# A change to a kernel

A Trainium2 kernel in Tile. Each change is traced through the code before it is run; then its result is given, and at the end why.

## The inputs

The reference program's inputs, by name, type and shape:

~~~text
x: float32 [16, 1024, 128]
adj: int32 [1024, 1024]
L0_gnn_Wq: float32 [128, 128]
L0_gnn_Wk: float32 [128, 128]
L0_gnn_Wv: float32 [128, 128]
L0_gnn_Wo: float32 [128, 128]
L0_gnn_bo: float32 [128]
L0_gnn_ln1_g: float32 [128]
L0_gnn_ln1_b: float32 [128]
L0_gnn_W1: float32 [128, 256]
L0_gnn_b1: float32 [256]
L0_gnn_W2: float32 [256, 128]
L0_gnn_b2: float32 [128]
L0_gnn_ln2_g: float32 [128]
L0_gnn_ln2_b: float32 [128]
L1_gnn_Wq: float32 [128, 128]
L1_gnn_Wk: float32 [128, 128]
L1_gnn_Wv: float32 [128, 128]
L1_gnn_Wo: float32 [128, 128]
L1_gnn_bo: float32 [128]
L1_gnn_ln1_g: float32 [128]
L1_gnn_ln1_b: float32 [128]
L1_gnn_W1: float32 [128, 256]
L1_gnn_b1: float32 [256]
L1_gnn_W2: float32 [256, 128]
L1_gnn_b2: float32 [128]
L1_gnn_ln2_g: float32 [128]
L1_gnn_ln2_b: float32 [128]
L2_gnn_Wq: float32 [128, 128]
L2_gnn_Wk: float32 [128, 128]
L2_gnn_Wv: float32 [128, 128]
L2_gnn_Wo: float32 [128, 128]
L2_gnn_bo: float32 [128]
L2_gnn_ln1_g: float32 [128]
L2_gnn_ln1_b: float32 [128]
L2_gnn_W1: float32 [128, 256]
L2_gnn_b1: float32 [256]
L2_gnn_W2: float32 [256, 128]
L2_gnn_b2: float32 [128]
L2_gnn_ln2_g: float32 [128]
L2_gnn_ln2_b: float32 [128]
L3_gnn_W: float32 [128, 128]
L3_gnn_a_src: float32 [128]
L3_gnn_a_dst: float32 [128]
L3_gnn_ln_gamma: float32 [128]
L3_gnn_ln_beta: float32 [128]
~~~

## The kernel

This version passes the check below. Parts that the changes do not touch are left out, as marked.

~~~python
from collections import deque
from contextlib import ExitStack
import concourse.bass as bass
import concourse.tile as tile
from concourse import mybir
from concourse.masks import make_identity
from concourse._compat import with_exitstack
F32 = mybir.dt.float32
# ... lines 9 to 15 stand in the diff
AX = mybir.AxisListType
P = 128
H = 8
HD = 16
G = 2
J = 4
SLOT = 32
EPS = 1e-5
MASKED = -1e30
FLOOR = -1e29
NEG_SLOPE = 0.2
# ... lines 27 to 34 stand in the diff
LAYER = ["Wq", "Wk", "Wv", "Wo", "bo", "ln1_g", "ln1_b", "W1", "b1", "W2", "b2", "ln2_g", "ln2_b"]
LAST = ["W", "a_src", "a_dst", "ln_gamma", "ln_beta"]
def rows_of(v, n=P):
    return bass.AP(tensor=v.tensor, offset=v.offset, ap=[[0, n], [1, v.shape[0]]])
def gnn_stack(tc: tile.TileContext, a: dict, out: bass.AP):
    nc = tc.nc
    with tc.tile_pool(name="flag", bufs=1) as fp:
        flag = fp.tile([1, 1], I32, name="flag")
        fast_path(tc, a, out, flag)
# ... lines 44 to 75 stand in the diff
    mv = work.tile([P, NT, 2], F32, tag="mv", name="mv", bufs=2)
    rs = work.tile([P, NT], F32, tag="rs", name="rs", bufs=2)
    for t in range(NT):
        nc.vector.bn_stats(st[:, t, :], r[:, t, :])
    for t in range(NT):
        nc.vector.bn_aggr(mv[:, t, :], st[:, t, :])
    nc.vector.tensor_scalar(rs, mv[:, :, 1], EPS, None, op0=OP.add)
    nc.gpsimd.tensor_tensor(rs, rs, half_neg, OP.pow)
    for t in range(NT):
        nc.vector.tensor_scalar(r[:, t, :], r[:, t, :], mv[:, t, 0:1], rs[:, t:t + 1],
                                op0=OP.subtract, op1=OP.mult)
    nc.gpsimd.tensor_mul(r, r, gain[:, None, :].to_broadcast([P, NT, D]))
    nc.gpsimd.tensor_add(r, r, bias[:, None, :].to_broadcast([P, NT, D]))
@with_exitstack
def fast_path(ctx: ExitStack, tc: tile.TileContext, a: dict, out: bass.AP, flag):
    nc = tc.nc
    x_dram, adj = a["x"], a["adj"]
    B, N, D = x_dram.shape
    NT = N // P
    NH = N // 512
    L = 3
    FF = a["L0_gnn_W1"].shape[1]
    NF = FF // P
    const = ctx.enter_context(tc.tile_pool(name="const", bufs=1))
    work = ctx.enter_context(tc.tile_pool(name="work", bufs=1))
    psum = ctx.enter_context(tc.tile_pool(name="psum", bufs=1, space=bass.MemoryType.PSUM))
    def slot(dtype=F32):
# ... lines 103 to 110 stand in the diff
        t = work.tile([P, NT, D], F32, tag="x", name="x", bufs=TILES["x"])
# ... lines 112 to 118 stand in the diff
        return run
    identf = const.tile([P, P], F32)
    make_identity(nc, identf)
    identb = const.tile([P, P], BF16)
    nc.vector.tensor_copy(identb, identf)
    half_neg = const.tile([P, NT], F32)
# ... lines 125 to 198 stand in the diff
        return v[:, None, :].to_broadcast([P, n, D])
# ... lines 200 to 208 stand in the diff
        return (x, work.tile([P, NT, 6], F32, tag="st", name="st", bufs=4),
                work.tile([P, NT, 2], F32, tag="mv", name="mv", bufs=4))
    def stats(n, ts):
        z, st, mv = n
        for t in range(ts.start, ts.stop):
            nc.vector.bn_stats(st[:, t, :], z[:, t, :])
        for t in range(ts.start, ts.stop):
            nc.vector.bn_aggr(mv[:, t, :], st[:, t, :])
    def add_and_stats(n):
        def out(ts, ps):
            with soon():
                nc.vector.tensor_add(n[0][:, ts, :], v3(ps), n[0][:, ts, :])
            stats(n, ts)
        return out
    def normalise(n, ts):
        z, _, mv = n
        m, v = mv[:, ts, 0], mv[:, ts, 1]
        nc.gpsimd.tensor_scalar(m, m, -1.0, None, op0=OP.mult)
        nc.gpsimd.tensor_scalar(v, v, EPS, None, op0=OP.add)
        nc.gpsimd.tensor_tensor(v, v, half_neg[:, ts], OP.pow)
# ... lines 229 to 236 stand in the diff
            nc.vector.tensor_reduce(chk[:, k, checks[0]:checks[0] + 1].bitcast(I32), r.bitcast(I32), AX.X, op)
        checks[0] += 1
    def proj_tasks(m):
        b, l = blocks[m]
        w = W[l]
        s = {}
# ... lines 243 to 256 stand in the diff
        def split(n, h):
            def run():
                if h == 0:
                    state[n, m] = [work.tile([P, N], F32R, tag="hl", name=i, bufs=4) for i in ("hi", "lo")]
# ... lines 261 to 267 stand in the diff
            return run
        def v(h):
            def out(ts, ps):
# ... lines 271 to 279 stand in the diff
                t = work.tile([P, N], F32R, tag=n, name=n, bufs=4)
                r0 = (g * J + 2 * pp) * HD
                for i, part in enumerate(order):
                    nc.sync.dma_start(t[i:P:4, :].bitcast(F32), state[n, m][part][r0:r0 + 2 * HD, :].bitcast(F32))
                state[n, g, pp] = t
    def score_step(step):
        m, g, qh, kt = step
        e = e_tile()
        q0 = qh * 512
        for pp in range(2):
            q, k = state["Wq", g, pp], state["Wk", g, pp]
            ps = slot()
            for r in range(2):
                nc.tensor.matmul(ps[:, r * 512:(r + 1) * 512], k[64 * r:64 * r + 64, kt * P:(kt + 1) * P],
                                 q[64 * r:64 * r + 64, q0:q0 + 512], start=True, stop=True)
            ev = e[:, 2 * pp:2 * pp + 2, :]
            psv = ps.rearrange("p (r q) -> p r q", q=512)
            on_pool = pp == 0 and kt not in BOTH_ON_DVE
            m = (mask01 if on_pool else mask_add)[:, kt, q0:q0 + 512][:, None, :].to_broadcast([P, 2, 512])
            if on_pool:
                nc.scalar.activation(ev, psv, AF.Exp, scale=HD ** -0.5)
                nc.gpsimd.tensor_mul(ev, ev, m)
            else:
                nc.vector.tensor_add(ev, psv, m)
                nc.scalar.activation(ev, ev, AF.Exp, scale=HD ** -0.5)
        return e
# ... lines 306 to 312 stand in the diff
            if g == 0 and qh == 0:
                state["A"] = work.tile([P, 2, 16, G, HD], F32, tag="A", name="A", bufs=1)
                state["recs"] = work.tile([P, G, 2, 16], F32, tag="recs", name="recs", bufs=2)
            tt = work.tile([P, 16, SLOT], F32, tag="tt", name="tt", bufs=1)
            with soon():
                nc.vector.transpose(tt.rearrange("p a b -> p (a b)"), acc)
            rec = state["recs"][:, g, qh, :]
            nc.vector.reciprocal(rec, tt[:, :, HD])
            nc.gpsimd.tensor_mul(state["A"][:, qh, :, g, :], tt[:, :, :HD],
                                 rec[:, :, None].to_broadcast([P, 16, HD]))
        return run
    def post_tasks(b, l):
# ... lines 325 to 428 stand in the diff
                e, ps = s["e", u], bank()
# ... lines 430 to 436 stand in the diff
                    t = 2 * u + i
                    nc.vector.scalar_tensor_tensor(s["n"][0][:, t, :], pv[:, i, :D], s["col"][:, 3, t:t + 1],
                                                   state["x", b][:, t, :], op0=OP.mult, op1=OP.add)
                stats(s["n"], slice(2 * u, 2 * u + 2))
                if u % 2:
                    normalise(s["n"], slice(2 * u - 2, 2 * u + 2))
                if u == 3:
                    check_range(s["col"].rearrange("p c t -> p (c t)"))
# ... lines 445 to 462 stand in the diff
            chains.insert(0 if first else len(chains), chain)
        for n, task in enumerate(tasks):
            chain["queue"].append(task + (mark if n == len(tasks) - 1 else None,))
        return chain
    def take(chain):
        gap, f, tiles, mark = chain["queue"][0]
        if any(free[t[1:]] == 0 for t in tiles.split() if t[0] == "+"):
            return False
        chain["queue"].popleft()
        f()
        for t in tiles.split():
            free[t[1:]] += -1 if t[0] == "+" else 1
        done.add(mark)
        chain["due"] = now[0]
        if not chain["queue"]:
            chains.remove(chain)
        return True
    def piece():
        for chain in chains:
            if now[0] >= chain["due"] + chain["queue"][0][0] and take(chain):
                return
    def need(mark):
        while mark not in done:
            first = next(c for c in chains if any(q[3] == mark for q in c["queue"]))
# ... lines 487 to 496 stand in the diff
            half = step[:3]
# ... lines 498 to 504 stand in the diff
            av_step(step, e, accs[half], left[half] == NT - 1, left[half] == 0)
            if left[half]:
                continue
            m, g, qh = half
            b, l = blocks[m]
# ... lines 510 to 555 stand in the diff
    nc.vector.tensor_reduce(ei[:, 1:2], chk[:, 1, :].bitcast(I32), AX.X, OP.max)
    bad = const.tile([P, 2], F32)
    nc.vector.tensor_scalar(bad[:, 0:1], ei[:, 0:1], LOW_BITS, None, op0=OP.is_lt)
    nc.vector.tensor_scalar(bad[:, 1:2], ei[:, 1:2], HIGH_BITS, None, op0=OP.is_gt)
    ps = bank()
    nc.tensor.matmul(ps[:1, :2], ones, bad, start=True, stop=True)
    both = const.tile([1, 2], F32)
    nc.vector.tensor_copy(both, ps[:1, :2])
    nc.vector.tensor_add(flag, both[:, 0:1], both[:, 1:2])
@with_exitstack
def general_path(ctx: ExitStack, tc: tile.TileContext, a: dict, out: bass.AP):
    nc = tc.nc
    x_dram, adj = a["x"], a["adj"]
    B, N, D = x_dram.shape
    NT = N // P
    NH = N // 512
    L = 3
    NF = a["L0_gnn_W1"].shape[1] // P
    const = ctx.enter_context(tc.tile_pool(name="gconst", bufs=1))
    work = ctx.enter_context(tc.tile_pool(name="gwork", bufs=1))
    psum = ctx.enter_context(tc.tile_pool(name="gpsum", bufs=1, space=bass.MemoryType.PSUM))
    def slot():
        return psum.tile([P, N], F32, tag="s", name="s", bufs=3)
    def w4(name="w4"):
        return work.tile([P, N], F32, tag="w4", name=name, bufs=6)
    identf = const.tile([P, P], F32)
# ... lines 582 to 590 stand in the diff
            nc.gpsimd.memset(t, 0.0)
            nc.sync.dma_start(t[:, :, :HD], a[f"L{l}_gnn_{n}"].rearrange("i (h d) -> i h d", d=HD))
            W[l][n] = t
    wl = {}
    for n in LAST:
        src = a[f"L3_gnn_{n}"]
        if n == "W":
            t = const.tile([P, D], F32, name="W3")
            nc.scalar.dma_start(t, src)
        elif n in ("a_src", "a_dst"):
            t = const.tile([P, 1], F32, name=n)
            nc.scalar.dma_start(t, src.rearrange("(p o) -> p o", o=1))
        else:
            t = const.tile([P, D], F32, name=n)
            nc.scalar.dma_start(t, rows_of(src))
        wl[n] = t
    a_dst_all = const.tile([P, P], F32)
    nc.vector.tensor_copy(a_dst_all, wl["a_dst"].to_broadcast([P, P]))
    mask = const.tile([P, NT, N], BF16)
    for t in range(NT):
        ai = work.tile([P, N], I32, tag="w4", name="ai", bufs=6)
        nc.sync.dma_start(ai, adj[t * P:(t + 1) * P, :])
        nc.vector.tensor_scalar(mask[:, t, :], ai, 0.0, MASKED, op0=OP.is_equal, op1=OP.mult)
    def transposed(src, name):
        ps = slot()
        for t in range(NT):
            nc.tensor.transpose(ps[:, t * P:(t + 1) * P], src[:, t, :], identf)
        dst = w4(name)
        nc.scalar.copy(dst, ps)
        return dst
    def v3(ps):
        return ps.rearrange("p (t d) -> p t d", d=D)
    def add_row(r, v):
        nc.gpsimd.tensor_add(r, r, v[:, None, :].to_broadcast([P, NT, D]))
# ... lines 625 to 629 left out
        nc.scalar.activation(e, e, AF.Exp, bias=mx[:, 1:2], scale=scale, accum_out=mx[:, 2:3])
        ps = slot()
# ... lines 632 to 636 left out
    def layer(l, x):
        w = W[l]
        xT = transposed(x, "xT")
# ... lines 640 to 649 left out
        ps = slot()
        for t in range(NT):
            nc.tensor.matmul(ps[:, t * P:(t + 1) * P], xT[:, t * P:(t + 1) * P], w["Wv"],
                             start=True, stop=True)
# ... lines 654 to 657 left out
        for t in range(NT):
            for h in range(H):
# ... lines 660 to 666 left out
                acc = psum.tile([P, 512], F32, tag="acc", name="acc", bufs=2)
# ... lines 668 to 673 left out
        aT = transposed(attn, "aT")
        ps = slot()
        for t in range(NT):
            nc.tensor.matmul(ps[:, t * P:(t + 1) * P], aT[:, t * P:(t + 1) * P], w["Wo"],
                             start=True, stop=True)
        x1 = work.tile([P, NT, D], F32, tag="x1", name="x1", bufs=1)
        nc.vector.tensor_add(x1, v3(ps), x)
        layer_norm(nc, work, half_neg, x1, w["ln1_g"], w["ln1_b"])
        x1T = transposed(x1, "x1T")
        add_row(x1, w["b2"])
        hT = []
# ... lines 685 to 687 left out
                nc.tensor.matmul(ps[:, h * 512:(h + 1) * 512], w["W1"][:, f * P:(f + 1) * P],
                                 x1T[:, h * 512:(h + 1) * 512], start=True, stop=True)
# ... lines 690 to 692 left out
        ps = slot()
        for t in range(NT):
            for f in range(NF):
                nc.tensor.matmul(ps[:, t * P:(t + 1) * P], hT[f][:, t * P:(t + 1) * P], w["W2"][:, f, :],
                                 start=(f == 0), stop=(f == NF - 1))
        nc.vector.tensor_add(x, v3(ps), x1)
        layer_norm(nc, work, half_neg, x, w["ln2_g"], w["ln2_b"])
    def last(x):
        xT = transposed(x, "xT")
        ps = slot()
        for h in range(NH):
            nc.tensor.matmul(ps[:, h * 512:(h + 1) * 512], wl["W"], xT[:, h * 512:(h + 1) * 512],
                             start=True, stop=True)
        hT = w4("hT3")
        nc.vector.tensor_copy(hT, ps)
        ps = slot()
        for t in range(NT):
            nc.tensor.matmul(ps[:, t * P:(t + 1) * P], xT[:, t * P:(t + 1) * P], wl["W"],
                             start=True, stop=True)
        hh = work.tile([P, NT, D], F32, tag="v", name="h", bufs=1)
        nc.scalar.copy(hh, v3(ps))
        ps = slot()
        for t in range(NT):
            nc.tensor.matmul(ps[:, t:t + 1], hT[:, t * P:(t + 1) * P], wl["a_src"], start=True, stop=True)
# ... lines 717 to 719 left out
        ps = slot()
# ... lines 721 to 725 left out
        y = work.tile([P, NT, D], F32, tag="x1", name="y", bufs=1)
        for t in range(NT):
# ... lines 728 to 731 left out
            acc = psum.tile([P, 512], F32, tag="acc", name="acc", bufs=2)
# ... lines 733 to 749 left out
def kernel(**inputs):
# ... lines 751 to 762 left out
    shape = inputs["x"].shape
# ... lines 764 to 768 left out
~~~

## The check

Each version is built for the chip and then run in the instruction-level simulator with its race detector on. The run must end, and the outputs must be finite and agree with the reference within bounds. A version can fail by a data race, a semaphore race, a deadlock, NaN or inf, wrong values, a read of memory that it has not written, or a refusal by the build. The simulator fills memory that was never written with NaN and refuses most reads of bytes that still belong to an earlier tile. Tile gives a tile its slot at its first write; tiles of one tag take their slots in the order in which the code first writes them, while other ready work may be reordered; a deadlock over slots is found when the kernel is built.

## Change 1, to the kernel above

~~~diff
--- before.py
+++ after.py
@@ -9,7 +9,6 @@
 F32R = mybir.dt.float32r
 BF16 = mybir.dt.bfloat16
 I32 = mybir.dt.int32
-F8 = mybir.dt.float8e4
 F8W = mybir.dt.float8e5
 AF = mybir.ActivationFunctionType
 OP = mybir.AluOpType
@@ -27,8 +26,8 @@
 SOON = 120
 LANES = 4
 AHEAD = 4
-BOTH_ON_DVE = (1, 4, 7)
-TILES = {"w4": 4, "x": LANES + 1, "last": 1}
+BOTH_ON_DVE = (2, 5, 7)
+TILES = {"w": 10, "x": LANES + 1, "last": 2}
 BLOCKED = -57344.0
 LOW_BITS = 507307272.0
 HIGH_BITS = 1621981420.0
@@ -44,32 +43,29 @@
         bad = nc.values_load(flag[0:1, 0:1], min_val=0, max_val=1024)
         with tc.If(bad > 0):
             general_path(tc, a, out)
-def load_weights(nc, pool, a, L, lnames):
-    W = []
-    for l in range(L):
-        w = {}
-        for n in lnames:
-            src = a[f"L{l}_gnn_{n}"]
-            if n in ("Wq", "Wk"):
-                t = pool.tile([P, src.shape[1]], F32, name=f"{n}{l}")
-                for g in range(G):
-                    nc.sync.dma_start(t.rearrange("p (g j d) -> p g j d", g=G, j=J)[:, g],
-                                      src.rearrange("i (j g d) -> i g j d", g=G, j=J)[:, g])
-            elif n == "b1":
-                t = pool.tile([P, src.shape[0] // P], F32, name=f"{n}{l}")
-                nc.scalar.dma_start(t, src.rearrange("(f p) -> p f", p=P))
-            elif n == "W2":
-                t = pool.tile([P, src.shape[0] // P, src.shape[1]], F32, name=f"{n}{l}")
-                nc.scalar.dma_start(t, src.rearrange("(f p) d -> p f d", p=P))
-            elif len(src.shape) == 2:
-                t = pool.tile([P, src.shape[1]], F32, name=f"{n}{l}")
-                nc.scalar.dma_start(t, src)
-            else:
-                t = pool.tile([P, src.shape[0]], F32, name=f"{n}{l}")
-                nc.scalar.dma_start(t, rows_of(src))
-            w[n] = t
-        W.append(w)
-    return W
+def load_layer(nc, queue, pool, a, l, names):
+    w = {}
+    for n in names:
+        src = a[f"L{l}_gnn_{n}"]
+        if n in ("Wq", "Wk"):
+            t = pool.tile([P, src.shape[1]], F32, name=f"{n}{l}")
+            for g in range(G):
+                queue.dma_start(t.rearrange("p (g j d) -> p g j d", g=G, j=J)[:, g],
+                                src.rearrange("i (j g d) -> i g j d", g=G, j=J)[:, g])
+        elif n == "b1":
+            t = pool.tile([P, src.shape[0] // P], F32, name=f"{n}{l}")
+            queue.dma_start(t, src.rearrange("(f p) -> p f", p=P))
+        elif n == "W2":
+            t = pool.tile([P, src.shape[0] // P, src.shape[1]], F32, name=f"{n}{l}")
+            queue.dma_start(t, src.rearrange("(f p) d -> p f d", p=P))
+        elif len(src.shape) == 2:
+            t = pool.tile([P, src.shape[1]], F32, name=f"{n}{l}")
+            queue.dma_start(t, src)
+        else:
+            t = pool.tile([P, src.shape[0]], F32, name=f"{n}{l}")
+            queue.dma_start(t, rows_of(src))
+        w[n] = t
+    return w
 def layer_norm(nc, work, half_neg, r, gain, bias):
     _, NT, D = r.shape
     st = work.tile([P, NT, 6], F32, tag="st", name="st", bufs=2)
@@ -103,8 +99,8 @@
         return psum.tile([P, N], dtype, tag="s", name="s", bufs=3)
     def bank():
         return psum.tile([P, 512], F32, tag="t", name="t", bufs=1)
-    def w4(dtype=F32, name="w4"):
-        return work.tile([P, N], dtype, tag="w4", name=name, bufs=TILES["w4"])
+    def half_tile(name):
+        return work.tile([P, 512], F32, tag="w", name=name, bufs=TILES["w"])
     def e_tile():
         return work.tile([P, J, 512], F32, tag="e", name="e", bufs=6)
     def load_x(b):
@@ -112,7 +108,9 @@
         nc.sync.dma_start(t, x_dram[b].rearrange("(t p) d -> p t d", p=P))
         return t
     assert B % LANES == 0 and NT == 8 and D == H * HD == P and N == 2 * 512
-    state = {("x", b): load_x(b) for b in range(LANES)}
+    state = {("x", 0): load_x(0)}
+    W = [load_layer(nc, nc.sync, const, a, 0, ("Wq", "Wk"))]
+    W[0].update(load_layer(nc, nc.scalar, const, a, 0, ("Wv", "bo")))
     def fetch(b):
         def run():
             state["x", b] = load_x(b)
@@ -125,74 +123,95 @@
     nc.gpsimd.memset(half_neg, -0.5)
     ones = const.tile([P, 1], F32)
     nc.gpsimd.memset(ones, 1.0)
+    blocked = const.tile([P, 1], F32)
+    nc.gpsimd.memset(blocked, BLOCKED)
     chk = const.tile([P, 2, B * (L + 1)], F32)
-    W = load_weights(nc, const, a, L, [n for n in LAYER if n not in ("ln1_b", "ln2_b")])
-    ln2_b_last = const.tile([P, D], F32)
-    nc.scalar.dma_start(ln2_b_last, rows_of(a[f"L{L - 1}_gnn_ln2_b"]))
-    for l in range(L):
-        for n in ("ln1_g", "ln1_b", "ln2_g", "ln2_b"):
-            t = const.tile([P, 1], F32, name=f"{n}c{l}")
-            nc.scalar.dma_start(t, a[f"L{l}_gnn_{n}"].rearrange("(p o) -> p o", o=1))
-            W[l][n + "c"] = t
-        for n, m, k in (("ln1_b", "b2", l), ("ln2_b", "bo", l + 1)):
-            if k < L:
-                t = work.tile([P, D], F32, tag="row", name="row", bufs=2)
-                nc.scalar.dma_start(t, rows_of(a[f"L{l}_gnn_{n}"]))
-                nc.gpsimd.tensor_add(W[k][m], W[k][m], t)
-    mask01 = const.tile([P, NT, N], F8)
+    mask01 = const.tile([P, NT, N], BF16)
     mask_add = const.tile([P, NT, N], F8W)
+    rows_in = []
     for t in range(NT):
-        ai = w4(I32, "ai")
+        if t < 6:
+            ai = work.tile([P, 2, N], I32, tag="e", name="ai", bufs=6)
+            ai, ab = ai[:, 0], ai.bitcast(BF16)[:, 1, :N]
+        else:
+            ai = work.tile([P, N], I32, tag="Wk", name="ai", bufs=4)
+            ab = work.tile([P, N], BF16, tag="Wq", name="ab", bufs=4)
         nc.sync.dma_start(ai, adj[t * P:(t + 1) * P, :])
-        ab = work.tile([P, N], BF16, tag="hl", name="ab", bufs=4)
+        rows_in.append((ai, ab))
+    def masks(t):
+        ai, ab = rows_in[t]
         nc.vector.tensor_scalar(ab, ai, 0.0, None, op0=OP.not_equal)
         ps = slot(BF16)
         for k in range(NT):
             nc.tensor.transpose(ps[:, k * P:(k + 1) * P], ab[:, k * P:(k + 1) * P], identb)
         psv = ps.rearrange("p (k q) -> p k q", q=P)
-        nc.vector.tensor_copy(mask01[:, :, t * P:(t + 1) * P], psv, saturate=False)
-        nc.vector.tensor_scalar(mask_add[:, :, t * P:(t + 1) * P], psv, 1.0, -BLOCKED,
-                                op0=OP.subtract, op1=OP.mult, saturate=False)
+        nc.vector.tensor_copy(mask01[:, :, t * P:(t + 1) * P], psv)
+        nc.scalar.activation(mask_add[:, :, t * P:(t + 1) * P], psv, AF.Identity, scale=-BLOCKED, bias=blocked,
+                             saturate=False)
+    def norm_weights(queue, l):
+        for n in ("ln1_g", "ln1_b", "ln2_g", "ln2_b"):
+            t = const.tile([P, 1], F32, name=f"{n}c{l}")
+            queue.dma_start(t, a[f"L{l}_gnn_{n}"].rearrange("(p o) -> p o", o=1))
+            W[l][n + "c"] = t
+    def add_bias(queue, n, l, m, k):
+        t = work.tile([P, D], F32, tag="row", name="row", bufs=2)
+        queue.dma_start(t, rows_of(a[f"L{l}_gnn_{n}"]))
+        nc.gpsimd.tensor_add(W[k][m], W[k][m], t)
+    def first_weights():
+        W[0].update(load_layer(nc, nc.scalar, const, a, 0, ("Wo", "b2", "W1", "b1", "W2", "ln1_g", "ln2_g")))
+        norm_weights(nc.scalar, 0)
+        add_bias(nc.scalar, "ln1_b", 0, "b2", 0)
     wl = {}
     w_nodes = const.tile([P, D + 2], F32)
-    for n in LAST:
-        src = a[f"L3_gnn_{n}"]
-        if n == "W":
-            t = w_nodes[:, :D]
-            nc.scalar.dma_start(t, src)
-        elif n in ("a_src", "a_dst"):
-            t = const.tile([P, 1], F32, name=n)
-            nc.scalar.dma_start(t, src.rearrange("(p o) -> p o", o=1))
-        else:
-            t = const.tile([P, D], F32, name=n)
-            nc.scalar.dma_start(t, rows_of(src))
-        wl[n] = t
-    a2 = const.tile([P, 2], F32)
-    nc.vector.tensor_copy(a2[:, 0:1], wl["a_src"])
-    nc.vector.tensor_copy(a2[:, 1:2], wl["a_dst"])
-    ps = bank()
-    nc.tensor.transpose(ps[:, :P], w_nodes[:, :D], identf)
-    w3t = work.tile([P, P], F32, tag="row", name="w3t", bufs=2)
-    nc.vector.tensor_copy(w3t, ps[:, :P])
-    ps = bank()
-    nc.tensor.matmul(ps[:, :2], w3t, a2, start=True, stop=True)
-    nc.vector.tensor_copy(w_nodes[:, D:], ps[:, :2])
+    ln2_b_last = const.tile([P, D], F32)
+    def other_weights():
+        for l in range(1, L):
+            W.append(load_layer(nc, nc.sync, const, a, l, [n for n in LAYER if n not in ("ln1_b", "ln2_b")]))
+            norm_weights(nc.sync, l)
+            add_bias(nc.sync, "ln2_b", l - 1, "bo", l)
+            add_bias(nc.sync, "ln1_b", l, "b2", l)
+        nc.sync.dma_start(ln2_b_last, rows_of(a[f"L{L - 1}_gnn_ln2_b"]))
+        for n in LAST:
+            src = a[f"L3_gnn_{n}"]
+            if n == "W":
+                t = w_nodes[:, :D]
+                nc.sync.dma_start(t, src)
+            elif n in ("a_src", "a_dst"):
+                t = const.tile([P, 1], F32, name=n)
+                nc.sync.dma_start(t, src.rearrange("(p o) -> p o", o=1))
+            else:
+                t = const.tile([P, D], F32, name=n)
+                nc.sync.dma_start(t, rows_of(src))
+            wl[n] = t
+    def last_weights():
+        a2 = const.tile([P, 2], F32)
+        nc.vector.tensor_copy(a2[:, 0:1], wl["a_src"])
+        nc.vector.tensor_copy(a2[:, 1:2], wl["a_dst"])
+        ps = bank()
+        nc.tensor.transpose(ps[:, :P], w_nodes[:, :D], identf)
+        w3t = work.tile([P, P], F32, tag="row", name="w3t", bufs=2)
+        nc.vector.tensor_copy(w3t, ps[:, :P])
+        ps = bank()
+        nc.tensor.matmul(ps[:, :2], w3t, a2, start=True, stop=True)
+        nc.vector.tensor_copy(w_nodes[:, D:], ps[:, :2])
     v_bufs = []
     for i in range(2):
-        t = const.tile([P, NT, H, SLOT], F32, name=f"v{i}")
+        t = const.tile([P, NT, H, HD + 1], F32, name=f"v{i}")
         nc.gpsimd.memset(t, 1.0)
         v_bufs.append(t)
     def soon():
         return tc.high_priority(offset=SOON)
-    def transpose_half(dst, src, h, gain=None, bias=None):
+    def transpose_half(name, src, h, gain=None, bias=None):
+        dst = half_tile(name)
         ps = bank()
         for t in range(4):
             nc.tensor.transpose(ps[:, t * P:(t + 1) * P], src[:, 4 * h + t, :], identf)
         with soon():
             if gain is None:
-                nc.scalar.copy(dst[:, h * 512:(h + 1) * 512], ps)
+                nc.scalar.copy(dst, ps)
             else:
-                nc.scalar.activation(dst[:, h * 512:(h + 1) * 512], ps, AF.Identity, scale=gain, bias=bias)
+                nc.scalar.activation(dst, ps, AF.Identity, scale=gain, bias=bias)
+        return dst
     def v3(ps):
         return ps.rearrange("p (t d) -> p t d", d=D)
     def rows(v, n=NT):
@@ -200,9 +219,8 @@
     def project(lhs, rhs, h, out):
         ps = bank()
         for t in range(4):
-            at = (4 * h + t) * P
             for f in range(len(lhs)):
-                nc.tensor.matmul(ps[:, t * P:(t + 1) * P], lhs[f][:, at:at + P], rhs[f],
+                nc.tensor.matmul(ps[:, t * P:(t + 1) * P], lhs[f][:, t * P:(t + 1) * P], rhs[f],
                                  start=(f == 0), stop=(f == len(lhs) - 1))
         out(slice(4 * h, 4 * h + 4), ps)
     def with_stats(x):
@@ -229,8 +247,9 @@
         for t in range(ts.start, ts.stop):
             nc.gpsimd.tensor_scalar(z[:, t, :], z[:, t, :], mv[:, t, 0:1], mv[:, t, 1:2], op0=OP.add, op1=OP.mult)
     def scale_shift(z, gain, bias):
-        nc.gpsimd.tensor_mul(z, z, rows(gain))
-        nc.gpsimd.tensor_add(z, z, rows(bias))
+        n = z.shape[1]
+        nc.gpsimd.tensor_mul(z, z, rows(gain, n))
+        nc.gpsimd.tensor_add(z, z, rows(bias, n))
     checks = [0]
     def check_range(r):
         for k, op in enumerate((OP.min, OP.max)):
@@ -243,14 +262,12 @@
         def t0(h):
             def run():
                 x = state["x", b]
-                if h == 0:
-                    s["xT"] = w4(name="xT")
                 if l == 0:
-                    transpose_half(s["xT"], x, h)
+                    s["xT", h] = transpose_half("xT", x, h)
                     if h == 1:
                         nc.gpsimd.tensor_add(x, x, rows(w["bo"]))
                 else:
-                    transpose_half(s["xT"], x, h, W[l - 1]["ln2_gc"], W[l - 1]["ln2_bc"])
+                    s["xT", h] = transpose_half("xT", x, h, W[l - 1]["ln2_gc"], W[l - 1]["ln2_bc"])
                     if h == 1:
                         scale_shift(x, W[l - 1]["ln2_g"], w["bo"])
             return run
@@ -261,7 +278,7 @@
                 hi, lo = state[n, m]
                 c = slice(h * 512, (h + 1) * 512)
                 ps = bank()
-                nc.tensor.matmul(ps, w[n], s["xT"][:, c], start=True, stop=True)
+                nc.tensor.matmul(ps, w[n], s["xT", h], start=True, stop=True)
                 with soon():
                     nc.scalar.copy(hi[:, c], ps)
                     nc.vector.tensor_sub(lo[:, c], ps, hi[:, c].bitcast(F32))
@@ -271,9 +288,9 @@
                 with soon():
                     nc.scalar.copy(v_bufs[m % 2][:, ts].rearrange("p t h s -> p (t h) s")[:, :, :HD],
                                    ps.rearrange("p (m d) -> p m d", d=HD))
-            return lambda: project([s["xT"]], [w["Wv"]], h, out)
+            return lambda: project([s["xT", h]], [w["Wv"]], h, out)
         pieces = [t0(0), t0(1), split("Wk", 0), split("Wk", 1), split("Wq", 0), split("Wq", 1), v(0), v(1)]
-        return [(2 if n in (3, 4, 5, 6) else 1, f, {0: "+w4", 7: "-w4"}.get(n, "")) for n, f in enumerate(pieces)]
+        return [(2 if n in (3, 4, 5, 6) else 1, f, {0: "+w", 1: "+w", 6: "-w", 7: "-w"}.get(n, "")) for n, f in enumerate(pieces)]
     def stack(m, g):
         for n, order in (("Wk", (0, 1, 0, 1)), ("Wq", (0, 0, 1, 1))):
             for pp in range(2):
@@ -306,7 +323,7 @@
     def av_step(step, e, acc, first, last):
         m, g, qh, kt = step
         for j in range(J):
-            nc.tensor.matmul(acc[j * SLOT:(j + 1) * SLOT, :], v_bufs[m % 2][:, kt, 2 * j + g, :], e[:, j, :],
+            nc.tensor.matmul(acc[j * SLOT:j * SLOT + HD + 1, :], v_bufs[m % 2][:, kt, 2 * j + g, :], e[:, j, :],
                              start=first, stop=last)
     def finish(g, qh, acc):
         def run():
@@ -325,104 +342,119 @@
         w = W[l]
         s = {}
         att, recs = state["A"], state["recs"]
-        def gather():
-            s["aT"] = w4(name="aT")
-            nc.vector.transpose(s["aT"], att.rearrange("p h k g d -> p (h k g d)"))
-            check_range(recs.rearrange("p g h k -> p (g h k)"))
+        def gather(h):
+            def run():
+                s["aT", h] = half_tile("aT")
+                nc.vector.transpose(s["aT", h], att[:, h].rearrange("p k g d -> p (k g d)"))
+                if h == 1:
+                    check_range(recs.rearrange("p g h k -> p (g h k)"))
+            return run
         def out_proj(h):
             def run():
                 if h == 0:
                     s["n1"] = with_stats(state["x", b])
-                project([s["aT"]], [w["Wo"]], h, add_and_stats(s["n1"]))
+                project([s["aT", h]], [w["Wo"]], h, add_and_stats(s["n1"]))
                 normalise(s["n1"], slice(4 * h, 4 * h + 4))
             return run
-        def x1t(h):
-            def run():
-                if h == 0:
-                    s["x1T"] = w4(name="x1T")
+        def x1t(h, alone=False):
+            def run():
                 x1 = s["n1"][0]
-                transpose_half(s["x1T"], x1, h, w["ln1_gc"], w["ln1_bc"])
-                if h == 1:
+                s["x1T", h] = transpose_half("x1T", x1, h, w["ln1_gc"], w["ln1_bc"])
+                if alone:
+                    scale_shift(x1[:, 4 * h:4 * h + 4, :], w["ln1_g"], w["b2"])
+                elif h == 1:
                     scale_shift(x1, w["ln1_g"], w["b2"])
             return run
         def ffn1(f, h):
             def run():
-                if h == 0:
-                    s["h", f] = w4(name="hT")
-                c = slice(h * 512, (h + 1) * 512)
+                s["h", f, h] = half_tile("hT")
                 ps = bank()
-                nc.tensor.matmul(ps, w["W1"][:, f * P:(f + 1) * P], s["x1T"][:, c], start=True, stop=True)
+                nc.tensor.matmul(ps, w["W1"][:, f * P:(f + 1) * P], s["x1T", h], start=True, stop=True)
                 with soon():
-                    nc.scalar.activation(s["h", f][:, c], ps, AF.Relu, bias=w["b1"][:, f:f + 1], scale=1.0)
+                    nc.scalar.activation(s["h", f, h], ps, AF.Relu, bias=w["b1"][:, f:f + 1], scale=1.0)
             return run
         def ffn2(h):
             def run():
                 if h == 0:
                     s["n2"] = with_stats(state["x", b])
-                project([s["h", f] for f in range(NF)], [w["W2"][:, f, :] for f in range(NF)], h,
+                project([s["h", f, h] for f in range(NF)], [w["W2"][:, f, :] for f in range(NF)], h,
                         add_and_stats(s["n2"]))
                 normalise(s["n2"], slice(4 * h, 4 * h + 4))
             return run
-        return ([(2, gather, "+w4"), (1, out_proj(0), ""), (1, out_proj(1), "-w4"), (5, x1t(0), "+w4"), (1, x1t(1), "")]
-                + [(1, ffn1(f, h), ("+w4", "-w4")[h] if h == 0 or f == NF - 1 else "") for h in range(2) for f in range(NF)]
-                + [(1, ffn2(0), ""), (1, ffn2(1), "-w4 -w4")])
+        def both():
+            gather(0)()
+            gather(1)()
+        together = [(2, both, "+w +w"), (1, out_proj(0), "-w"), (1, out_proj(1), "-w"), (5, x1t(0), "+w"), (1, x1t(1), "+w")]
+        for h in range(2):
+            together += [(1, ffn1(0, h), "+w"), (1, ffn1(1, h), "+w -w")]
+        together += [(1, ffn2(0), "-w -w"), (1, ffn2(1), "-w -w")]
+        alone = [[(1, gather(h), "+w"), (1, out_proj(h), "-w"), (3, x1t(h, True), "+w"), (1, ffn1(0, h), "+w"),
+                  (1, ffn1(1, h), "+w -w"), (1, ffn2(h), "-w -w")] for h in range(2)]
+        return together, alone
+    g_rows = const.tile([P, N], F32R)
+    h_rows = const.tile([P, 512], F32R)
     def last_tasks(b):
         s = {}
+        g0 = 32 * (b % 2)
         def xt(h):
             def run():
                 w = W[L - 1]
                 if h == 0:
-                    s["xT"] = w4(name="xT")
                     s["col"] = work.tile([P, 4, NT], F32, tag="col", name="col", bufs=2)
-                    s["hd"] = work.tile([P, NT, D + 1], F32, tag="hd", name="hd", bufs=1)
+                    s["hd"] = [work.tile([P, 4, D + 1], F32, tag="w", name="hd", bufs=TILES["w"]) for _ in range(2)]
                     s["n"] = with_stats(state["x", b])
-                    s["gh"] = work.tile([P, 2, N], F32R, tag="gh", name="gh", bufs=1)
-                transpose_half(s["xT"], state["x", b], h, w["ln2_gc"], w["ln2_bc"])
+                s["xT", h] = transpose_half("xT", state["x", b], h, w["ln2_gc"], w["ln2_bc"])
                 if h == 1:
                     scale_shift(state["x", b], w["ln2_g"], ln2_b_last)
             return run
         def nodes(t0, t1):
             def run():
-                col, hd, ts = s["col"], s["hd"], slice(t0, t1)
+                col, ts = s["col"], slice(t0, t1)
+                halves = [slice(max(t0, 4 * h), min(t1, 4 * h + 4)) for h in range(2)]
+                halves = [(c, s["hd"][c.start // 4][:, c.start % 4:(c.stop - 1) % 4 + 1, :])
+                          for c in halves if c.start < c.stop]
                 ps = bank()
                 for t in range(t0, t1):
-                    nc.tensor.matmul(ps[:, (t - t0) * (D + 2):(t - t0 + 1) * (D + 2)], s["xT"][:, t * P:(t + 1) * P],
-                                     w_nodes, start=True, stop=True)
+                    nc.tensor.matmul(ps[:, (t - t0) * (D + 2):(t - t0 + 1) * (D + 2)],
+                                     s["xT", t // 4][:, t % 4 * P:(t % 4 + 1) * P], w_nodes, start=True, stop=True)
                 pv = ps[:, :(t1 - t0) * (D + 2)].rearrange("p (t d) -> p t d", d=D + 2)
                 with soon():
                     nc.scalar.activation(col[:, 2, ts], pv[:, :, D + 1], AF.Exp, scale=NEG_SLOPE)
                     nc.scalar.activation(col[:, 0:2, ts].rearrange("p c t -> p t c"), pv[:, :, D:], AF.Exp,
                                          scale=1 - NEG_SLOPE)
-                    nc.vector.tensor_mul(hd[:, ts, :D], pv[:, :, :D], col[:, 2, ts, None].to_broadcast([P, t1 - t0, D]))
-                nc.scalar.copy(hd[:, ts, D], col[:, 2, ts])
+                    for c, hd in halves:
+                        nc.vector.tensor_mul(hd[:, :, :D], pv[:, c.start - t0:c.stop - t0, :D],
+                                             col[:, 2, c, None].to_broadcast([P, c.stop - c.start, D]))
+                for c, hd in halves:
+                    nc.scalar.copy(hd[:, :, D], col[:, 2, c])
             return run
         def rows_gh():
-            gh = s["gh"]
             ps = bank()[:2 * NT, :P]
             nc.tensor.transpose(ps, s["col"][:, 0:2, :].rearrange("p c t -> p (c t)"), identf)
             parts = work.tile([2 * NT, 2, P], F32R, tag="parts", name="parts", bufs=1)
             with soon():
                 nc.scalar.copy(parts[:, 0, :], ps)
                 nc.vector.tensor_sub(parts[:, 1, :], ps, parts[:, 0, :].bitcast(F32))
-            for k, order in enumerate(((0, 0, 1, 1), (0, 1, 0, 1))):
-                for i, part in enumerate(order):
-                    for r in range(2):
-                        nc.sync.dma_start(gh[64 * r + i:64 * r + i + 1, k, :].bitcast(F32),
-                                          parts[k * NT:(k + 1) * NT, part, :].bitcast(F32))
+            for r in range(2):
+                queue = nc.scalar if r and b == B - 1 else nc.sync
+                for i in range(4):
+                    row = 64 * r + g0 + i
+                    queue.dma_start(g_rows[row:row + 1, :].bitcast(F32), parts[:NT, i // 2, :].bitcast(F32))
+                    queue.dma_start(h_rows[row:row + 1, :].bitcast(F32),
+                                    parts[NT + 4 * r:NT + 4 * r + 4, i % 2, :].bitcast(F32))
         def edges(u):
             def run():
                 e = s["e", u] = e_tile().rearrange("p j (c q) -> p (j c) q", q=256)
-                gh = s["gh"]
                 for c in range(2):
                     ps = slot()
-                    for j in (0, 2, 1, 3):
-                        t = 4 * c + j
-                        r = slice(64 * (j // 2), 64 * (j // 2) + 4)
-                        nc.tensor.matmul(ps[:, j * 256:(j + 1) * 256], gh[r, 1, t * P:(t + 1) * P],
-                                         gh[r, 0, u * 256:(u + 1) * 256], start=True, stop=True)
-                    nc.vector.scalar_tensor_tensor(e[:, 4 * c:4 * c + 4, :], ps.rearrange("p (j q) -> p j q", q=256), 1.0,
-                                                   mask01[:, 4 * c:4 * c + 4, u * 256:(u + 1) * 256],
-                                                   op0=OP.max, op1=OP.mult)
+                    for i in range(2):
+                        for r in range(2):
+                            row = slice(64 * r + g0, 64 * r + g0 + 4)
+                            nc.tensor.matmul(ps[:, (2 * r + i) * 256:(2 * r + i + 1) * 256],
+                                             h_rows[row, (2 * i + c) * P:(2 * i + c + 1) * P],
+                                             g_rows[row, u * 256:(u + 1) * 256], start=True, stop=True)
+                    nc.vector.scalar_tensor_tensor(e[:, c:NT:2, :], ps.rearrange("p (j q) -> p j q", q=256), 1.0,
+                                                   mask01[:, c:NT:2, u * 256:(u + 1) * 256], op0=OP.max, op1=OP.mult)
             return run
         def aggregate(u):
             def run():
@@ -430,7 +462,7 @@
                 for i in range(2):
                     for t in range(NT):
                         nc.tensor.matmul(ps[:, i * (D + 1):(i + 1) * (D + 1)], e[:, t, i * P:(i + 1) * P],
-                                         s["hd"][:, t, :], start=(t == 0), stop=(t == NT - 1))
+                                         s["hd"][t // 4][:, t % 4, :], start=(t == 0), stop=(t == NT - 1))
                 pv = ps[:, :2 * (D + 1)].rearrange("p (i d) -> p i d", d=D + 1)
                 nc.vector.reciprocal(s["col"][:, 3, 2 * u:2 * u + 2], pv[:, :, D])
                 for i in range(2):
@@ -445,18 +477,19 @@
             return run
         def end():
             y = s["n"][0]
-            scale_shift(y, wl["ln_gamma"], wl["ln_beta"])
-            nc.sync.dma_start(out[b].rearrange("(t p) d -> p t d", p=P), y)
-        return ([(5, xt(0), "+w4 +last"), (1, xt(1), ""), (2, nodes(0, 3), ""), (2, nodes(3, 6), ""), (2, nodes(6, 8), "-w4"),
-                 (2, rows_gh, ""), (8, edges(0), ""), (2, edges(1), ""), (1, aggregate(0), ""),
-                 (2, edges(2), ""), (1, aggregate(1), ""), (2, edges(3), ""), (1, aggregate(2), ""),
-                 (2, aggregate(3), ""), (4, end, "-x -last")])
+            for h in range(2):
+                scale_shift(y[:, 4 * h:4 * h + 4, :], wl["ln_gamma"], wl["ln_beta"])
+                nc.sync.dma_start(out[b].rearrange("(t p) d -> p t d", p=P)[:, 4 * h:4 * h + 4], y[:, 4 * h:4 * h + 4, :])
+        return [(5, xt(0), "+w +last +w +w"), (1, xt(1), "+w"), (2, nodes(0, 3), ""), (2, nodes(3, 6), ""), (2, nodes(6, 8), "-w -w"),
+                (2, rows_gh, ""), (8, edges(0), ""), (2, edges(1), ""), (1, aggregate(0), ""),
+                (2, edges(2), ""), (1, aggregate(1), ""), (2, edges(3), ""), (1, aggregate(2), ""),
+                (2, aggregate(3), ""), (4, end, "-x -last -w -w")]
     blocks = [(b, l) for p in range(0, B, LANES) for l in range(L) for b in range(p, p + LANES)]
     chains = []
-    done = {("fetch", b) for b in range(LANES)}
+    done = {("fetch", b) for b in range(2)}
     now = [0]
     free = dict(TILES)
-    free["x"] -= LANES
+    free["x"] -= 2
     def put(tasks, mark, chain=None, first=False):
         if chain is None:
             chain = {"due": now[0], "queue": deque()}
@@ -487,10 +520,17 @@
             assert take(first) or any(take(c) for c in list(chains) if c is not first)
     put(proj_tasks(0), ("proj", 0))
     need(("proj", 0))
+    for t in range(NT):
+        masks(t)
     stack(0, 0)
+    first_weights()
+    fetch(1)()
+    sums = psum.tile([P, 512], F32, tag="acc", name="acc", bufs=1)
+    nc.vector.memset(sums, 0.0)
     waiting = deque()
     accs, left = {}, {}
     last_attn = []
+    final = []
     def av_due(n):
         for item in [w for w in waiting if w[2] <= n]:
             step, e, _ = item
@@ -498,7 +538,7 @@
             if half not in accs:
                 if accs:
                     continue
-                accs[half] = psum.tile([P, 512], F32, tag="acc", name="acc", bufs=1)
+                accs[half] = sums
                 left[half] = NT
             waiting.remove(item)
             left[half] -= 1
@@ -510,46 +550,59 @@
             while g == 0 and qh == 0 and last_attn:
                 need(last_attn.pop())
             finish(g, qh, accs.pop(half))()
-            if g == G - 1 and qh == 1:
-                post = post_tasks(b, l)
+            if m == len(blocks) - 1:
+                if g == G - 1:
+                    if qh == 0:
+                        final.append(post_tasks(b, l)[1])
+                    put(final[0][qh], ("final", qh), first=True)
+                    if qh == 1:
+                        put(last_tasks(b), ("last", b), chains[0])
+            elif g == G - 1 and qh == 1:
+                post = post_tasks(b, l)[0]
                 chain = put(post[:1], ("attn", b, l))
                 put(post[1:], ("post", b, l), chain)
                 last_attn.append(("attn", b, l))
                 if l == L - 1:
                     put(last_tasks(b), ("last", b), chain)
-                    if b + LANES < B:
-                        put([(0, fetch(b + LANES), "+x")], ("fetch", b + LANES))
     n = 0
     with tc.manual_schedule(engines={mybir.EngineType.PE}):
         for m, (b, l) in enumerate(blocks):
-            for g in range(G):
-                for qh in range(2):
-                    for kt in range(NT):
-                        now[0] = n
-                        at = n % 32
-                        if at == 1:
-                            stack(m, 1)
-                        if m + 1 < len(blocks):
-                            if at == 6:
-                                need(("post",) + (blocks[m + 1][0], blocks[m + 1][1] - 1) if blocks[m + 1][1] else
-                                     ("fetch", blocks[m + 1][0]))
-                                put(proj_tasks(m + 1), ("proj", m + 1), first=True)
-                            if at == 19:
-                                need(("proj", m + 1))
-                                stack(m + 1, 0)
-                        step = m, g, qh, kt
-                        e = score_step(step)
-                        waiting.append((step, e, n + AHEAD))
-                        av_due(n)
-                        piece()
-                        n += 1
+            order = [(g, qh) for g in range(G) for qh in range(2)]
+            if m == len(blocks) - 1:
+                order.sort(key=lambda x: x[1])
+            for at, (g, qh, kt) in enumerate((g, qh, kt) for g, qh in order for kt in range(NT)):
+                now[0] = n
+                if at == 1:
+                    stack(m, 1)
+                if n == 3:
+                    other_weights()
+                if n == 40:
+                    last_weights()
+                if at == 0 and m + 2 < len(blocks) and blocks[m + 2][1] == 0:
+                    put([(0, fetch(blocks[m + 2][0]), "+x")], ("fetch", blocks[m + 2][0]))
+                if m + 1 < len(blocks):
+                    if at == 6:
+                        need(("post",) + (blocks[m + 1][0], blocks[m + 1][1] - 1) if blocks[m + 1][1] else
+                             ("fetch", blocks[m + 1][0]))
+                        put(proj_tasks(m + 1), ("proj", m + 1), first=True)
+                    if at == 19:
+                        need(("proj", m + 1))
+                        stack(m + 1, 0)
+                step = m, g, qh, kt
+                e = score_step(step)
+                waiting.append((step, e, n + AHEAD))
+                av_due(n)
+                piece()
+                n += 1
         for n in range(n, n + 2 * AHEAD):
             now[0] = n
             av_due(n)
             piece()
         while chains:
             now[0] += 1
-            piece()
+            for chain in list(chains):
+                if now[0] >= chain["due"] + chain["queue"][0][0]:
+                    take(chain)
     ext = const.tile([P, 2], F32)
     ei = ext.bitcast(I32)
     nc.vector.tensor_reduce(ei[:, 0:1], chk[:, 0, :].bitcast(I32), AX.X, OP.min)
@@ -582,9 +635,7 @@
     make_identity(nc, identf)
     half_neg = const.tile([P, NT], F32)
     nc.gpsimd.memset(half_neg, -0.5)
-    W = []
-    for w in load_weights(nc, const, a, L, [n for n in LAYER if n not in ("Wq", "Wk")]):
-        W.append(w)
+    W = [load_layer(nc, nc.scalar, const, a, l, [n for n in LAYER if n not in ("Wq", "Wk")]) for l in range(L)]
     for l in range(L):
         for n in ("Wq", "Wk"):
             t = const.tile([P, H, SLOT], F32, name=f"{n}{l}")
~~~

### Trace

1. The diff, hunk by hunk.
- Constants: `F8` goes, `BOTH_ON_DVE` changes, `TILES` becomes w 10, x 5, last 2.
- `load_layer` replaces `load_weights` and takes a queue.
- Tag `w` half tiles [P,512] replace `w4`.
- Start: only x0 is loaded, `rows_in` borrows tags `e`, `Wk`, `Wq`, and `mask01` becomes BF16.
- Weights load in two calls at the start, in `first_weights` and in `other_weights` (n == 3); `last_weights` (n == 40) fills `w_nodes` columns D:.
- `v_bufs` slot width goes from 32 to 17, and `av_step` writes 17 rows per quadrant.
- One PSUM tile `sums` carries all accumulations.
- `post_tasks` returns `together` and `alone`. `last_tasks` uses `g_rows`, `h_rows` and split `hd`.
- Fetches move, the last block runs qh-major, and the drain loop serves every chain.

2. Names. `F8` was used only by the old `mask01`. Block 0 projections need Wq, Wk, Wv and bo, and both load calls come before `put(proj_tasks(0))`. `first_weights` supplies Wo, W1, b1, W2, b2 and the norms before the loop. Layer 1 is first needed at block 4, after n == 3. `w_nodes` gets columns D: at n == 40, and the first last chain comes after block 8. The general path names layers with the same keys. Closed.

3. Borrowed tiles. `ai` is [P,2,1024] I32, 8 KiB, equal to e's [P,4,512] F32. The right side of `ai, ab = ai[:, 0], ai.bitcast(BF16)[:, 1, :N]` uses the old `ai`, so `ab` lies in the second half and does not overlap. Rows 6 and 7 take two of four slots in Wk and Wq. All eight masks are emitted before `stack(0, 0)` and before any `e_tile`, so later owners wait only on earlier work.

4. Mask values. `scale=-BLOCKED, bias=blocked` gives 57344*1-57344 = 0 and 0-57344 = -57344, the old pair of values. The scalar engine may read bf16 PSUM and takes a [P,1] bias, as the Trainium skill says on its ScalarE page. Whether the builder's `activation` takes `saturate` is not settled by printed lines. A small doubt stays.

5. Does `finish` read unwritten PSUM? The transpose reads 128 partitions, while matmuls write rows 32j to 32j+16. Rows 32j+17 to 32j+31 are covered by `nc.vector.memset(sums, 0.0)` over the whole tile before the loop. The skill's PSUM page says `first_mm` clears bits, not data, so they stay 0. After transposition they are columns 17 to 31 of `tt`, and only 0 to 16 are read. Row 16 is the ones column, as `[:, :, :HD]` leaves index 16 at 1.0. The next half's `start` matmul into `sums` waits on that transpose through the same tile. PSUM stays 3*2+1+1 = 8 banks.

6. Half tiles. `att[:, h]` flattens to 512 columns, the old columns 512h on, and `project` now indexes t*P within the half. `hd` in `nodes(3, 6)`: c = 3:4 gives local 3:4, and c = 4:6 gives local 0:(5%4)+1 = 0:2. `nodes(6, 8)` gives 2:4, and `nodes(0, 3)` gives 0:3. All eight blocks are written, column D included. `hd` is 4*129*4 = 2064 bytes, so the tag grows to that, before padding.

7. Edges mapping. `h_rows` row set r holds t = 4r..4r+3. The matmul with (i, r) uses slice 2i+c, so t = 4r+2i+c, and lands in column block j = 2r+i. The destination `e[:, c:NT:2]` index j is c+2j = c+4r+2i. Equal. Hi/lo orders i//2 and i%2 match (0,0,1,1) and (0,1,0,1).

8. Row tiles. K is 4 at start partition 0, 32, 64 or 96, all allowed by the skill's tensor page. Do two row tiles write one bank? r=0 writes columns 0 to 511 and r=1 writes 512 to 1023, so each has its own bank.

9. Can lane b+2 overwrite rows of b before they are read? `g0` depends on b % 2, and "last" allows two chains. Chain b is older and stands ahead of b+1 with equal delays, so b reaches `end` first. For B-1, inserted in front, B-3 would have to outlive B-2, which the same ordering excludes.

10. Counter `w`. `take` tests only `== 0`, so "+w +last +w +w" with one free would go to -2. Does that occur? Steady block: `both` near at 5 (+2); projections near 7 and 8 (+2), back at 17 and 18; x1T and hT peak at 5 with projections gone; `xt(0)` near 30 if no other last chain delays it, with at most an older chain's 2 `hd`, so at least 8 are free. Next block at 5: old hd 2 + new last 4 + aT 2 = 8. Projections then bring at most 10, and `nodes(6, 8)` releases 2 about then. No trip was found where three are taken with fewer than three free, though contention was only estimated.

11. Last block. The order is (0,0),(1,0),(0,1),(1,1). A is created on the first. After (1,0), near at 19, `final[0][0]` is queued first; its delays 1,1,3,1,1,1 finish near 28. Half 1 is queued near at 35, so `s["n1"]` and `s["n2"]` exist. `put(last_tasks(b), ..., chains[0])` hits the chain just inserted at 0, so `xt` follows `ffn2(1)`. Half-wise `scale_shift(x1[:, 4 * h:4 * h + 4, :]...)` follows that half's transposes. `st` and `mv`: n1, n2 and two last chains make 4 of 4.

12. Fetches. x0 and x1 are counted by `free["x"] -= 2`. Fetch 2 is queued at m=0 and needed at m=1; fetch 3 is queued at m=1. For a second group, fetch 4 takes the fifth slot and fetch 5 waits for last(0), which `need` can advance. `chk` gets B*L + B columns, as before: `both` checks once and `alone` once at h == 1.

13. Space per partition, before padding: mask01 +8192; w 10*2064-16384 = +4256; v_bufs 2*(4352-8192) = -7680; hd -4128; gh -8192; g_rows and h_rows +6144. Net -1408, so space does not grow.

14. Weighing. No fault follows from the printed lines. The riskiest new access is the full transpose of `sums` with 15 unwritten rows per quadrant, closed by `nc.vector.memset(sums, 0.0)`. The remaining risk is slot accounting in `take`, which would show as a deadlock, and after it the `saturate` argument. The forecast is that the version passes.

Verdict before the run: it passes the check (chance of passing: 77 in 100).

### Result

The version passed the check.

## Why change 1 passed

A near version read memory that it had not written, or went out of bounds:

~~~text
RuntimeError: Attempt to read data for psum tensor acc_478 (id: 28) accessed memory that's potentially conflicting with
  - acc_311 (line 558, id: 17)
~~~

From that version to this one (the hunks that bear on the fault; 13 others are left out):

~~~diff
--- before.py
+++ after.py
@@ -519,4 +526,6 @@
     first_weights()
     fetch(1)()
+    sums = psum.tile([P, 512], F32, tag="acc", name="acc", bufs=1)
+    nc.vector.memset(sums, 0.0)
     waiting = deque()
     accs, left = {}, {}
@@ -530,5 +539,5 @@
                 if accs:
                     continue
-                accs[half] = psum.tile([P, 512], F32, tag="acc", name="acc", bufs=1)
+                accs[half] = sums
                 left[half] = NT
             waiting.remove(item)
@@ -556,5 +565,4 @@
                 if l == L - 1:
                     put(last_tasks(b), ("last", b), chain)
-    nc.vector.memset(psum.tile([P, 512], F32, tag="acc", name="acc", bufs=1), 0.0)
     n = 0
     with tc.manual_schedule(engines={mybir.EngineType.PE}):
~~~

The riskiest point is the accumulator. `acc[j * SLOT:j * SLOT + HD + 1, :]` now writes 17 rows of each 32, yet `nc.vector.transpose(tt.rearrange("p a b -> p (a b)"), acc)` reads all 128. The other 15 rows per quadrant need bytes written under the same tile. `nc.vector.memset(sums, 0.0)` writes them once and `accs[half] = sums` makes every half use that tile. By the skill's PSUM page, a starting matmul clears bits, not data, so rows no matmul names keep their zeros. Their values become columns 17 to 31 of `tt`, which are never read.

The near version zeroed a throwaway tile, `nc.vector.memset(psum.tile([P, 512], F32, tag="acc", name="acc", bufs=1), 0.0)`, then took a new `acc` tile for each half. The single slot held the zeros physically, but they belonged to the earlier tile. The message says so: a read of `acc_478` met memory of `acc_311`, and its line 558 is that memset, counted from the hunk header. The transpose as the reader is likely, since the message names no instruction. The deciding rule is the checker's stated one: most reads of bytes that still belong to an earlier tile are refused. In the kernel before the change, `v_bufs` was `SLOT` wide, so the matmuls wrote all 32 rows.

On a chip. No chip run of this version is shown, and a pass in the simulator leaves that open.

The trace in hindsight. The forecast was right. Step 5 decided it: it found the 15 unwritten rows per quadrant and closed them with the memset of the shared tile. It did not spell out that a fresh tile per half would lose those zeros, which is what the near run shows. The recounts hold: 8 banks, 2064 bytes, the -1408 byte net of the listed tiles. Step 10 rested on estimated contention and step 4 left the `saturate` argument open; step 9 argued chain order without running it. The pass settles these for the checked run: the build accepted the argument and no deadlock or wrong value appeared. It proves nothing about other batch sizes.

To carry over. When matmuls are narrowed to part of a PSUM quadrant but a later instruction still reads all of it, check that the remaining rows were written under the same tile object, not by a memset of an earlier tile of that tag.
